# A change to a kernel

A Trainium2 kernel in raw Bass. Each change is traced through the code before it is run; then its result is given, and at the end why.

## The inputs

From the reference program:

~~~python
kernel_name = 'mk_metaformer_d1_conv_nchw128_r4_de9199'
_drawn_inputs = setup_inputs
def setup_inputs(seed: int=0):
    np.random.seed(seed)
    _w = jnp.asarray
    def _rec_inputs():
        import jax
        import jax.numpy as jnp
        _gk = jax.random.key(seed)
        x = -7.109e-05 + 0.9999 * jax.random.normal(jax.random.fold_in(_gk, 1), (8, 32, 64, 64), jnp.float32)
        return x
    x = _rec_inputs()
    def _L0_conv_setup():
        import jax, jax.numpy as jnp
        import numpy as np
        HEADS = 4
        DIM_HEAD = 32
        LN_EPS = 1e-05
        key = jax.random.key(seed)
        k1, k2, k3 = jax.random.split(key, 3)
        B, C, T, F = (8, 32, 64, 64)
        hidden = HEADS * DIM_HEAD
        x = jax.random.normal(k1, (B, C, T, F), dtype=jnp.float32)
        w_qkv = jax.random.normal(k2, (hidden * 3, C), dtype=jnp.float32) * (1.0 / np.sqrt(C))
        b_qkv = jnp.zeros((hidden * 3,), dtype=jnp.float32)
        w_out = jax.random.normal(k3, (C, hidden), dtype=jnp.float32) * (1.0 / np.sqrt(hidden))
        b_out = jnp.zeros((C,), dtype=jnp.float32)
        g_ln = jnp.ones((C,), dtype=jnp.float32)
        return {'x': x, 'w_qkv': w_qkv, 'b_qkv': b_qkv, 'w_out': w_out, 'b_out': b_out, 'g_ln': g_ln}
    _L0_conv_all = _L0_conv_setup()
    _L0_conv_in = {k: v for k, v in _L0_conv_all.items() if k in ('w_qkv', 'b_qkv', 'w_out', 'b_out', 'g_ln')}
    del _L0_conv_all
    def _L0_ffn_setup():
        import jax, jax.numpy as jnp
        import numpy as np
        B, N, D, C, E, K = (8, 2048, 32, 32, 8, 2)
        key = jax.random.key(seed)
        k0, k1, k2 = jax.random.split(key, 3)
        x = jax.random.normal(k0, (B, N, D), dtype=jnp.float32)
        router_w = jax.random.normal(k1, (D, E), dtype=jnp.float32) * 0.05
        router_b = jnp.zeros((E,), dtype=jnp.float32)
        expert_w = jax.random.normal(k2, (E, D, C), dtype=jnp.float32) * (1.0 / np.sqrt(D))
        expert_b = jnp.zeros((E, C), dtype=jnp.float32)
        return {'x': x, 'router_w': router_w, 'router_b': router_b, 'expert_w': expert_w, 'expert_b': expert_b}
    _L0_ffn_all = _L0_ffn_setup()
    _L0_ffn_in = {k: v for k, v in _L0_ffn_all.items() if k in ('router_w', 'router_b', 'expert_w', 'expert_b')}
    del _L0_ffn_all
    return {'x': x, 'L0_conv_w_qkv': _L0_conv_in['w_qkv'], 'L0_conv_b_qkv': _L0_conv_in['b_qkv'], 'L0_conv_w_out': _L0_conv_in['w_out'], 'L0_conv_b_out': _L0_conv_in['b_out'], 'L0_conv_g_ln': _L0_conv_in['g_ln'], 'L0_ffn_router_w': _L0_ffn_in['router_w'], 'L0_ffn_router_b': _L0_ffn_in['router_b'], 'L0_ffn_expert_w': _L0_ffn_in['expert_w'], 'L0_ffn_expert_b': _L0_ffn_in['expert_b']}
def setup_inputs(seed=0):
    import zlib
    import numpy as np
    out = dict(_drawn_inputs(seed))
    spreads = {'L0_conv_b_qkv': (0.0, 2.0),
     'L0_conv_b_out': (0.0, 0.1),
     'L0_conv_g_ln': (1.0, 0.2),
     'L0_ffn_router_b': (0.0, 0.1),
     'L0_ffn_expert_b': (0.0, 0.1)}
    factors = {'L0_conv_w_qkv': 8.0, 'L0_conv_w_out': 8.0}
    for name, (base, spread) in spreads.items():
        noise = np.random.default_rng([zlib.crc32(name.encode()), seed]).standard_normal(out[name].shape)
        drawn = base * np.exp(spread * noise) if base else spread * noise
        out[name] = jnp.asarray(drawn.astype(out[name].dtype))
    for name, factor in factors.items():
        out[name] = (out[name] * factor).astype(out[name].dtype)
    return out
~~~

## The kernel

This version passes the check below. Parts that the changes do not touch are left out, as marked.

~~~python
import concourse.bass as bass
from concourse import mybir
from contextlib import ExitStack
NB, C, N = 8, 32, 4096
HEADS, DH = 4, 32
CH = HEADS * DH
P = 128
G = N // P
J = P // C
T = G // J
E = 8
EPS = 1e-5
EPS_IN = 1e-6
# ... lines 14 to 19 stand in the diff
    ALU, ACT, AX = mybir.AluOpType, mybir.ActivationFunctionType, mybir.AxisListType
    x_v = x.rearrange("b c (j t) f -> b j c (t f)", j=J)
    out_v = out.rearrange("b c (j t) f -> b j c (t f)", j=J)
    ctx = ExitStack()
    with ctx:
        def sb(name, shape, dt=f32):
            return ctx.enter_context(nc.sbuf_tensor(name, shape, dt))
        def sem(name):
            return ctx.enter_context(nc.semaphore(name))
# ... lines 29 to 37 left out
        g_rep = sb("g_rep", [P, C])
        u_mean = sb("u_mean", [C + 1, HEADS])
        maxpick = sb("maxpick", [P, 16, CH], f16)
# ... lines 41 to 60 left out
        wscale = sb("wscale", [P, 3])
        winv = sb("winv", [P, 3])
        ws_q = w_stack[:, 0:CH]
        ws_k = w_stack[:, CH:2 * CH]
        ws_e = w_stack[:, 2 * CH:2 * CH + E * C]
        ws_r = w_stack[:, 2 * CH + E * C:NW]
        x_in = sb("x_in", [P, N // J])
        x_tok = sb("x_tok", [P, 2, G * C])
        LN = (1, 2, 3)
        centered = {k: sb(f"centered{k}", [P, G * C]) for k in LN}
# ... lines 71 to 78 left out
        rstd = {k: sb(f"rstd{k}", [P, G]) for k in LN}
        xhat = sb("xhat", [P, G, C + 1])
        xhat3 = sb("xhat3", [P, G, C])
        parts = {k: sb(f"parts{k}", [P, G, P], f16) for k in (1, 3)}
        stack = {k: sb(f"stack{k}", [P, N], f16) for k in (1, 3)}
# ... lines 84 to 87 left out
        ek = sb("ek", [P, 2, 4, CH])
        gnat = sb("gnat", [P, P])
        grec = sb("grec", [P, 1])
        gtr = sb("gtr", [C + 1, P])
        mix = sb("mix", [P, P])
# ... lines 93 to 95 left out
        qmax_tr = sb("qmax_tr", [P, 2, P], f16)
        eq = sb("eq", [P, 2, 4 * P])
        zrec = sb("zrec", [P, 2, 4, HEADS])
        heads = sb("heads", [P, G, CH])
        pairs = sb("pairs", [P, G, 2 * C])
        scaled = sb("scaled", [P, G * C])
        gained = sb("gained", [P, G * C])
        x2 = sb("x2", [P, G * C])
        logit = sb("logit", [P, G, E])
# ... lines 105 to 109 left out
        gates = sb("gates", [P, G, E])
# ... lines 111 to 114 left out
        gap = sb("gap", [P, G])
        e2 = sb("e2", [P, G])
        den = sb("den", [P, G])
        g1 = sb("g1", [P, G])
        g2 = sb("g2", [P, G])
        gated = sb("gated", [P, 2, E, 4, C])
        y_out = sb("y_out", [P, N // J])
        wide = ctx.enter_context(nc.psum_tensor("wide", [P, 2, 1024], f32))
        narrow = ctx.enter_context(nc.psum_tensor("narrow", [P, 2, 512], f32))
        ctxsum = ctx.enter_context(nc.psum_tensor("ctxsum", [P, 512], f32))
        small = ctx.enter_context(nc.psum_tensor("small", [P, 512], f32))
        loaded = sem("weights_loaded")
        made = sem("constants_made")
        setup_v = sem("setup_vector_steps")
        setup_t = sem("setup_tensor_steps")
        x_loaded = sem("x_loaded")
        stored = sem("stored")
        wide_full, wide_free = sem("wide_full"), sem("wide_free")
        narrow_full, narrow_free = sem("narrow_full"), sem("narrow_free")
        small_full, small_free = sem("small_full"), sem("small_free")
        ctx_free = sem("ctx_free")
        mean_ready = {k: sem(f"mean_ready{k}") for k in (1, 3)}
        center_ready = {k: sem(f"center_ready{k}") for k in LN}
        square_ready = {k: sem(f"square_ready{k}") for k in LN}
        rstd_ready = {k: sem(f"rstd_ready{k}") for k in LN}
        xhat_ready = {k: sem(f"xhat_ready{k}") for k in LN}
        parts_ready = {k: sem(f"parts_ready{k}") for k in (1, 3)}
        kmax_nat_ready = sem("kmax_nat_ready")
        ek_used = sem("ek_used")
        mixz_ready = sem("mixz_ready")
        qmax_nat_ready = sem("qmax_nat_ready")
        x2_ready = sem("x2_ready")
        gap_ready, e2_ready = sem("gap_ready"), sem("e2_ready")
# ... lines 148 to 156 stand in the diff
            def inc(self, ins):
                ins.then_inc(self.s, 1)
                self.n += 1
                return self
# ... lines 161 to 201 stand in the diff
            eng.wait_ge(free, at - slots + 1)
        block = ctx.enter_context(nc.Block())
        @block.sync
        def _(sp):
            def load(b):
                sp.dma_start(x_in[:, :], x_v[bass.ds(b, 1)].rearrange("b j c i -> (b j) c i")).then_inc(x_loaded, 16)
            load(0)
            sp.dma_start(w_nat[:, :, :], w_qkv.rearrange("(s p) c -> p s c", p=P)).then_inc(loaded, 16)
# ... lines 210 to 225 left out
            def store(b):
                sp.wait_ge(y_ready, OUTU * b + OUTU)
                sp.dma_start(out_v[bass.ds(b, 1)].rearrange("b j c i -> (b j) c i"), y_out[:, :]).then_inc(stored, 16)
                sp.wait_ge(stored, 16 * b + 16)
                sp.sem_inc(y_free, 1)
            def load_next(b):
                sp.wait_ge(mean_ready[1], b)
                load(b)
# ... lines 234 to 242 stand in the diff
        def _(pool):
            nc.gpsimd.memset(w_rows[:], 0.0).then_inc(made, 1)
            nc.gpsimd.memset(ones[:], 1.0).then_inc(made, 1)
            nc.gpsimd.memset(maxpick[:], 0.0).then_inc(made, 1)
            nc.gpsimd.memset(qk_nat[:], 0.0).then_inc(made, 1)
            nc.gpsimd.memset(kmax_nat[:], 0.0).then_inc(made, 1)
            nc.gpsimd.memset(gnat[:], 0.0).then_inc(made, 1)
            nc.gpsimd.memset(xhat[:, :, C:C + 1], 1.0).then_inc(made, 1)
# ... lines 251 to 285 left out
            def per_tile(stat):
                return stat[:].unsqueeze(2).broadcast_to([P, G, C])
            def tiles(flat):
                return flat.rearrange("p (g c) -> p g c", c=C)
            def center(k, src, b):
                pool.wait_ge(mean_ready[k], b + 1)
                nc.gpsimd.tensor_tensor(tiles(centered[k][:]), tiles(src), per_tile(nmean[k]),
                                        ALU.add).then_inc(center_ready[k], 1)
# ... lines 294 to 384 stand in the diff
            st = Chain(dve, setup_v, 0)
            dve.wait_ge(loaded, 16 * 15)
            dve.wait_ge(made, 21)
            for r in range(3):
                st.inc(nc.vector.tensor_copy(qk_nat[:, :, C * r:C * r + C], w_nat[:, 0:2, :]))
            for r in (96, 97):
                st.inc(nc.vector.tensor_copy(qk_nat[:, :, r:r + 1], b_nat[:, 0:2].unsqueeze(2)))
# ... lines 392 to 445 left out
            def tiles(flat):
                return flat.rearrange("p (g c) -> p g c", c=C)
            def over_experts(stat):
                return stat[:].unsqueeze(2).broadcast_to([P, G, E])
            def mean(k, c, src):
                c.inc(nc.vector.tensor_reduce(nsum[k][:], tiles(src), AX.X, ALU.add, negate=True))
                c.wait()
                nc.vector.tensor_scalar(nmean[k][:], nsum[k][:], 1.0 / C, None, ALU.mult).then_inc(mean_ready[k], 1)
            def inverse_root(k, c, b, eps):
# ... lines 455 to 472 left out
            def split(k, c, b, src):
                dve.wait_ge(xhat_ready[k], b + 1)
                c.inc(nc.vector.tensor_copy(parts[k][:, :, 0:C], src))
                nc.vector.tensor_copy(parts[k][:, :, 2 * C:3 * C], src).then_inc(parts_ready[k], 1)
                c.wait()
                nc.vector.tensor_tensor(parts[k][:, :, C:2 * C], src, parts[k][:, :, 0:C],
                                        ALU.subtract).then_inc(parts_ready[k], 1)
            def query_max(pos, c, g):
                for u in range(QMAX):
                    dve.wait_ge(wide_full, pos.w + pos.qmax + u + 1)
                    half = u // 2
                    nc.vector.tensor_reduce(nqmax[:, half, 32 * (u % 2):32 * (u % 2) + 32],
                                            wide[:, (pos.qmax + u) % 2, :].rearrange("p (a d) -> p a d", d=DH),
                                            AX.X, ALU.max, negate=True).then_inc(wide_free, 1)
                    if u % 2:
                        dve.wait_ge(wide_free, pos.w + pos.qmax + u + 1)
                        c.inc(nc.vector.tensor_copy(qmax_nat[:, half, 0, :], nqmax[:, half, :]))
# ... lines 490 to 503 stand in the diff
                        heads[:, 4 * u:4 * u + 4, :].rearrange("p t (h c) -> p t h c", h=HEADS),
                        src[:, :, 0:P].rearrange("p t (h c) -> p t h c", h=HEADS),
                        zrec[:, u % 2, :, :].unsqueeze(3).broadcast_to([P, 4, HEADS, C]),
                        ALU.mult).then_inc(wide_free, 1)
            def key_max(pos, c):
                for u in range(KMAX):
                    dve.wait_ge(wide_full, pos.w + pos.kmax + u + 1)
                    nc.vector.tensor_reduce(kmax[:, u:u + 1], wide[:, (pos.kmax + u) % 2, :], AX.X,
                                            ALU.max).then_inc(wide_free, 1)
                dve.wait_ge(wide_free, pos.w + pos.kmax + KMAX)
                c.inc(nc.vector.tensor_reduce(nkmax[:], kmax[:], AX.X, ALU.max, negate=True))
                c.wait()
                c.inc(nc.vector.tensor_copy(kmax_nat[:, 98:99], nkmax[:]))
# ... lines 517 to 522 stand in the diff
            def context(pos, c, f):
                dve.wait_ge(ek_used, KEXP * f + KEXP)
                c.inc(nc.vector.reciprocal(grec[:], ctxsum[:, C:C + 1]))
                c.wait()
                nc.vector.tensor_scalar(gnat[:, 0:C + 1], ctxsum[:, 0:C + 1], grec[:], None, ALU.mult).then_inc(ctx_free, 1)
                dve.wait_ge(small_full, pos.s + pos.gtr + 1)
                nc.vector.tensor_copy(gtr[:], small[0:C + 1, 0:P]).then_inc(small_free, 1)
                dve.wait_ge(small_full, pos.s + pos.mix + 1)
                nc.vector.tensor_tensor(mix[:], small[:, 0:P], ctxscale[:].rearrange("p h c -> p (h c)"),
                                        ALU.mult).then_inc(small_free, 1)
                dve.wait_ge(small_free, pos.s + pos.mix + 1)
                nc.vector.tensor_tensor(mixz[:, 0:P], mix[:], ctxbias[:].rearrange("p h c -> p (h c)"),
                                        ALU.add).then_inc(mixz_ready, 1)
            def route(pos, c):
                dve.wait_ge(small_full, pos.s + pos.logit + 1)
                nc.vector.tensor_copy(logit[:].rearrange("p g e -> p (g e)"), small[:, 0:G * E]).then_inc(small_free, 1)
                dve.wait_ge(small_free, pos.s + pos.logit + 1)
                def step(ins):
# ... lines 541 to 556 left out
            def make_gates(c, h):
                def step(ins):
                    c.inc(ins)
                    c.wait()
                dve.wait_ge(e2_ready, h + 1)
                step(nc.vector.tensor_scalar(den[:], e2[:], 1.0, None, ALU.add))
                step(nc.vector.reciprocal(g1[:], den[:]))
                step(nc.vector.tensor_scalar(g1[:], g1[:], wscale[:, 1:2], None, ALU.mult))
                step(nc.vector.tensor_tensor(g2[:], g1[:], e2[:], ALU.mult))
# ... lines 566 to 615 stand in the diff
            def mm(dst, lhs, rhs, start=True, stop=True):
                return nc.tensor.matmul(dst, lhs, rhs, start=start, stop=stop)
            def tr(dst, src, idt, start=True, stop=True):
                return nc.tensor.matmul(dst, src, idt, is_transpose=True, start=start, stop=stop)
# ... lines 620 to 631 left out
            def to_tokens(pos, f):
                pe.wait_ge(x_loaded, 16 * f + 16)
                for u in range(XT):
                    wait_slot(pe, narrow_free, pos.n + pos.xt + u, 2)
                    for t in range(4):
                        ins = tr(narrow[:, (pos.xt + u) % 2, P * t:P * t + P],
                                 x_in[:, 512 * u + P * t:512 * u + P * t + P], ident[:])
                    ins.then_inc(narrow_full, 1)
            def query_logits_by_token(pos):
                for u in range(QMAX):
                    wait_slot(pe, wide_free, pos.w + pos.qmax + u, 2)
                    for t in range(8):
                        tile = P * (8 * u + t)
                        ins = mm(wide[:, (pos.qmax + u) % 2, P * t:P * t + P], stack[1][:, tile:tile + P], ws_q)
                    ins.then_inc(wide_full, 1)
            def query_max_rows(pos, g):
                for half in range(2):
                    pe.wait_ge(qmax_nat_ready, 2 * g + half + 1)
                    wait_slot(pe, small_free, pos.s + pos.qtr + half, 1)
# ... lines 651 to 677 stand in the diff
                    wait_slot(pe, narrow_free, pos.n + off + u, 2)
                    for t in range(8):
                        ins = tr(narrow[:, (off + u) % 2, P // 2 * t:P // 2 * t + P // 2].bitcast(f16),
                                 parts[k][:, 8 * u + t, :], ident16[:])
                    ins.then_inc(narrow_full, 1)
            def key_logits_by_channel(pos):
                for u in range(KMAX):
                    pe.wait_ge(narrow_free, pos.n + pos.stack1 + u + 1)
                    wait_slot(pe, wide_free, pos.w + pos.kmax + u, 2)
                    for h in range(2):
                        at = 1024 * u + 512 * h
                        ins = mm(wide[:, (pos.kmax + u) % 2, 512 * h:512 * h + 512], ws_k, stack[1][:, at:at + 512])
                    ins.then_inc(wide_full, 1)
            def sum_context(pos, u):
                pe.wait_ge(narrow_free, pos.n + pos.kexp + u + 1)
                for t in range(4):
# ... lines 694 to 705 stand in the diff
                    for t in range(4):
                        tile = P * (4 * u + t)
                        ins = mm(narrow[:, (pos.kexp + u) % 2, P * t:P * t + P], stack[1][:, tile:tile + P], ws_kmax[:])
                    ins.then_inc(narrow_full, 1)
                    if u:
                        sum_context(pos, u - 1)
                sum_context(pos, KEXP - 1)
                pe.wait_ge(ctx_free, f + 1)
                wait_slot(pe, small_free, pos.s + pos.gtr, 1)
                tr(small[:, 0:P], gnat[:, :], ident[:]).then_inc(small_full, 1)
                pe.wait_ge(small_free, pos.s + pos.gtr + 1)
                mm(small[:, 0:P], gtr[:, :], u_mat[:, :]).then_inc(small_full, 1)
            def router(pos):
                pe.wait_ge(narrow_free, pos.n + pos.stack3 + STACK)
                wait_slot(pe, small_free, pos.s + pos.logit, 1)
# ... lines 721 to 766 stand in the diff
def kernel(**inputs):
    import numpy as _np
    import concourse.bacc as _bacc
# ... lines 770 to 781 left out
~~~

## The check

Each version is built for the chip and then run in the instruction-level simulator with its race detector on. The run must end, and the outputs must be finite and agree with the reference within bounds. A version can fail by a data race, a semaphore race, a deadlock, NaN or inf, wrong values, a read of memory that it has not written, or a refusal by the build. The simulator fills memory that was never written with NaN and refuses most reads of bytes that still belong to an earlier tile.

## Change 1, to the kernel above

~~~diff
--- before.py
+++ after.py
@@ -14,6 +14,9 @@
 SCALE = DH ** -0.5
 QMAX, NORM, KMAX, GATE = 4, 8, 4, 8
 QEXP, XT, STACK, KEXP, OUTU = 8, 2, 4, 8, 2
+STEPS = range(QEXP + 4)
+LAG = 4
+AT_STACK3, AT_ROUTE = 2, 3
 SETUP_V = 34
 def build(nc, x, w_qkv, b_qkv, w_out, b_out, g_ln, router_w, router_b, expert_w, expert_b, out):
     f32, f16, u32, i32 = mybir.dt.float32, mybir.dt.float16, mybir.dt.uint32, mybir.dt.int32
@@ -148,9 +151,10 @@
         gated_used = sem("gated_used")
         y_ready = sem("y_ready")
         y_free = sem("y_free")
-        front_v, mid_v, tail_v = sem("front_vector_steps"), sem("middle_vector_steps"), sem("tail_vector_steps")
-        mid_p = sem("middle_pool_steps")
-        FRONT_V, MID_V, TAIL_V = 16, 34, 18
+        ln1_v, kq_v = sem("layernorm1_vector_steps"), sem("key_query_vector_steps")
+        ln23_v, route_v = sem("layernorm23_vector_steps"), sem("route_vector_steps")
+        heads_p, ln2_p = sem("heads_pool_steps"), sem("layernorm2_pool_steps")
+        LN1_V, KQ_V, LN23_V, ROUTE_V = 13, 13, 24, 18
         class Chain:
             def __init__(self, eng, s, base):
                 self.eng, self.s, self.base, self.n = eng, s, base, 0
@@ -161,41 +165,41 @@
             def wait(self):
                 self.eng.wait_ge(self.s, self.base + self.n)
         class Places:
-            def __init__(self, i, front, mid, tail):
+            def __init__(self, i, cur, prev, nxt):
                 if isinstance(i, int):
-                    a, b, c = min(i, NB), min(max(i - 1, 0), NB), max(i - 2, 0)
-                    self.w, self.n, self.s = 4 * a + 12 * b + 8 * c, 14 * a + 8 * b + 6 * c, 3 * a + 2 * b + c
+                    a, b, c = max(min(i + 1, NB), 0), max(min(i, NB), 0), max(i - 1, 0)
+                    self.w, self.n, self.s = 16 * b + 8 * c, 2 * a + 20 * b + 6 * c, 5 * b + c
                 else:
-                    self.w, self.n, self.s = 24 * i - 28, 28 * i - 20, 6 * i - 4
+                    self.w, self.n, self.s = 24 * i - 8, 28 * i - 4, 6 * i - 1
                 w = n = s = 0
-                if front:
-                    self.xt, n = n, n + XT
-                if mid:
-                    self.qmax, w = w, w + QMAX
-                    self.qtr, s = s, s + 2
-                if tail:
-                    self.stack3, n = n, n + STACK
-                    self.logit, s = s, s + 1
-                if mid:
-                    self.qexp, n = n, n + QEXP
-                    self.norm, w = w, w + NORM
-                if tail:
-                    self.gate, w = w, w + GATE
-                    self.out, n = n, n + OUTU
-                if front:
+                if cur:
                     self.stack1, n = n, n + STACK
                     self.kmax, w = w, w + KMAX
-                    self.ktr, s = s, s + 1
+                    self.qmax, w = w, w + QMAX
+                    self.ktr, self.qtr, self.gtr, self.mix, s = 0, 1, 3, 4, 5
                     self.kexp, n = n, n + KEXP
-                    self.gtr, s = s, s + 1
-                    self.mix, s = s, s + 1
+                if nxt:
+                    self.xt, n = n, n + XT
+                self.logit = s
+                self.qexp, self.norm, self.gate, self.out = {}, {}, {}, {}
+                for step in STEPS:
+                    if prev and step == AT_STACK3:
+                        self.stack3, n = n, n + STACK
+                    if cur and step < QEXP:
+                        self.qexp[step], n = n, n + 1
+                    if cur and 0 <= step - 1 < NORM:
+                        self.norm[step - 1], w = w, w + 1
+                    if prev and 0 <= step - LAG < GATE:
+                        self.gate[step - LAG], w = w, w + 1
+                    if prev and step - LAG - 1 in (0, 4):
+                        self.out[(step - LAG - 1) // 4], n = n, n + 1
         def run(engine, iteration):
-            iteration(0, True, False, False)
-            iteration(1, True, True, False)
-            with engine.Fori(2, NB) as i:
+            iteration(-1, False, False, True)
+            iteration(0, True, False, True)
+            with engine.Fori(1, NB - 1) as i:
                 iteration(i, True, True, True)
-            iteration(NB, False, True, True)
-            iteration(NB + 1, False, False, True)
+            iteration(NB - 1, True, True, False)
+            iteration(NB, False, True, False)
         def wait_slot(eng, free, at, slots):
             if isinstance(at, int) and at < slots:
                 return
@@ -234,9 +238,9 @@
             sp.sem_inc(y_free, 1)
             load_next(1)
             load_next(2)
-            with sp.Fori(2, NB - 1) as i:
-                load_next(i + 1)
-                store(i - 2)
+            with sp.Fori(1, NB - 2) as i:
+                load_next(i + 2)
+                store(i - 1)
             for b in range(NB - 3, NB):
                 store(b)
         @block.gpsimd
@@ -294,91 +298,102 @@
             def scale(k, dst, b):
                 pool.wait_ge(rstd_ready[k], b + 1)
                 return nc.gpsimd.tensor_tensor(dst, tiles(centered[k][:]), per_tile(rstd[k]), ALU.mult)
-            def iteration(i, front, mid, tail):
-                f, g, pos = i, i - 1, Places(i, front, mid, tail)
-                if front:
-                    pool.wait_ge(narrow_free, pos.n + pos.xt + XT)
-                    center(1, x_tok[:, f % 2, :], f)
-                    if mid:
-                        pool.wait_ge(ek_used, KEXP * f)
-                    scale(1, xhat[:, :, 0:C], f).then_inc(xhat_ready[1], 1)
-                if mid:
-                    c = Chain(pool, mid_p, 3 * g)
-                    pool.wait_ge(wide_free, pos.w + pos.norm + NORM)
-                    c.inc(nc.gpsimd.tensor_tensor(pairs[:], heads[:, :, 0:2 * C], heads[:, :, 2 * C:4 * C], ALU.add))
+            def sum_heads(pos, c, f, q):
+                pool.wait_ge(wide_free, pos.w + pos.norm[2 * q + 1] + 1)
+                here = slice(8 * q, 8 * q + 8)
+                c.inc(nc.gpsimd.tensor_tensor(pairs[:, here, :], heads[:, here, 0:2 * C], heads[:, here, 2 * C:4 * C],
+                                              ALU.add))
+                c.wait()
+                c.inc(nc.gpsimd.tensor_tensor(tiles(centered[2][:])[:, here, :], pairs[:, here, 0:C],
+                                              pairs[:, here, C:2 * C], ALU.add))
+                c.wait()
+                nc.gpsimd.tensor_tensor(tiles(gained[:])[:, here, :], tiles(centered[2][:])[:, here, :],
+                                        g_rep[:].unsqueeze(1).broadcast_to([P, 8, C]),
+                                        ALU.mult).then_inc(center_ready[2], 1)
+            def iteration(i, cur, prev, nxt):
+                f, g, n, pos = i, i - 1, i + 1, Places(i, cur, prev, nxt)
+                if prev:
+                    c = Chain(pool, ln2_p, g)
+                    pool.wait_ge(rstd_ready[2], g + 1)
+                    c.inc(nc.gpsimd.tensor_tensor(tiles(scaled[:]), tiles(gained[:]), per_tile(rstd[2]), ALU.mult))
                     c.wait()
-                    nc.gpsimd.tensor_tensor(tiles(centered[2][:]), pairs[:, :, 0:C], pairs[:, :, C:2 * C],
-                                            ALU.add).then_inc(center_ready[2], 1)
-                    c.inc(scale(2, tiles(scaled[:]), g))
-                    c.wait()
-                    c.inc(nc.gpsimd.tensor_tensor(tiles(gained[:]), tiles(scaled[:]),
-                                                  g_rep[:].unsqueeze(1).broadcast_to([P, G, C]), ALU.mult))
-                    c.wait()
-                    if tail:
-                        pool.wait_ge(narrow_full, pos.n + pos.out + OUTU)
-                    nc.gpsimd.tensor_tensor(x2[:], gained[:], x_tok[:, g % 2, :], ALU.add).then_inc(x2_ready, 1)
+                    nc.gpsimd.tensor_tensor(x2[:], scaled[:], x_tok[:, g % 2, :], ALU.add).then_inc(x2_ready, 1)
                     pool.wait_ge(x2_ready, g + 1)
                     center(3, x2[:], g)
                     scale(3, xhat3[:], g).then_inc(xhat_ready[3], 1)
+                if nxt:
+                    center(1, x_tok[:, n % 2, :], n)
+                c = Chain(pool, heads_p, 8 * f)
+                if cur:
+                    sum_heads(pos, c, f, 0)
+                    sum_heads(pos, c, f, 1)
+                if nxt:
+                    if cur:
+                        pool.wait_ge(ek_used, KEXP * f + KEXP)
+                    scale(1, xhat[:, :, 0:C], n).then_inc(xhat_ready[1], 1)
+                if cur:
+                    sum_heads(pos, c, f, 2)
+                    sum_heads(pos, c, f, 3)
             run(pool, iteration)
         @block.scalar
         def _(act):
             act.wait_ge(setup_v, SETUP_V)
             def square(k, b):
-                act.wait_ge(center_ready[k], b + 1)
+                act.wait_ge(center_ready[k], 4 * b + 4 if k == 2 else b + 1)
                 nc.scalar.activation(squares[k][:], centered[k][:], ACT.Square).then_inc(square_ready[k], 1)
             def copy_stack(k, pos, off):
                 for u in range(STACK):
                     act.wait_ge(narrow_full, pos.n + off + u + 1)
                     nc.scalar.copy(stack[k][:, 1024 * u:1024 * u + 1024],
                                    narrow[:, (off + u) % 2, :].bitcast(f16)).then_inc(narrow_free, 1)
-            def key_exp(pos, f, units, front_only):
+            def key_exp(pos, f, units):
                 for u in units:
                     act.wait_ge(narrow_full, pos.n + pos.kexp + u + 1)
-                    if not (front_only and u < 2):
+                    if not (isinstance(f, int) and KEXP * f + u < 2):
                         act.wait_ge(ek_used, KEXP * f + u - 1)
                     nc.scalar.activation(ek[:, u % 2, :, :].rearrange("p a b -> p (a b)"),
                                          narrow[:, (pos.kexp + u) % 2, :], ACT.Exp,
                                          scale=wscale[:, 0:1]).then_inc(narrow_free, 1)
-            def iteration(i, front, mid, tail):
-                f, g, h, pos = i, i - 1, i - 2, Places(i, front, mid, tail)
-                if front:
+            def iteration(i, cur, prev, nxt):
+                f, g, n, pos = i, i - 1, i + 1, Places(i, cur, prev, nxt)
+                if prev:
+                    square(2, g)
+                if cur:
+                    copy_stack(1, pos, pos.stack1)
+                    key_exp(pos, f, range(0, 6))
+                if prev:
+                    square(3, g)
+                if cur:
+                    key_exp(pos, f, range(6, KEXP))
+                if nxt:
                     for u in range(XT):
                         act.wait_ge(narrow_full, pos.n + pos.xt + u + 1)
-                        nc.scalar.copy(x_tok[:, f % 2, 512 * u:512 * u + 512],
+                        nc.scalar.copy(x_tok[:, n % 2, 512 * u:512 * u + 512],
                                        narrow[:, (pos.xt + u) % 2, :]).then_inc(narrow_free, 1)
-                if tail:
-                    copy_stack(3, pos, pos.stack3)
-                if front:
-                    square(1, f)
-                if mid:
-                    for u in range(QEXP):
-                        act.wait_ge(narrow_full, pos.n + pos.qexp + u + 1)
+                for step in STEPS:
+                    if prev and step == AT_STACK3:
+                        copy_stack(3, pos, pos.stack3)
+                    if cur and step < QEXP:
+                        u = step
+                        act.wait_ge(narrow_full, pos.n + pos.qexp[u] + 1)
                         if u >= 2:
-                            act.wait_ge(wide_full, pos.w + pos.norm + u - 1)
-                        nc.scalar.activation(eq[:, u % 2, :], narrow[:, (pos.qexp + u) % 2, :], ACT.Exp,
+                            act.wait_ge(wide_full, pos.w + pos.norm[u - 2] + 1)
+                        nc.scalar.activation(eq[:, u % 2, :], narrow[:, pos.qexp[u] % 2, :], ACT.Exp,
                                              scale=wscale[:, 0:1]).then_inc(narrow_free, 1)
-                if tail:
-                    act.wait_ge(gap_ready, h + 1)
-                    nc.scalar.activation(e2[:], gap[:], ACT.Exp, scale=wscale[:, 2:3]).then_inc(e2_ready, 1)
-                    for u in range(OUTU):
-                        act.wait_ge(narrow_full, pos.n + pos.out + u + 1)
+                    if nxt and step == 0:
+                        square(1, n)
+                    if prev and step == LAG - 1:
+                        act.wait_ge(gap_ready, g + 1)
+                        nc.scalar.activation(e2[:], gap[:], ACT.Exp, scale=wscale[:, 2:3]).then_inc(e2_ready, 1)
+                    if prev and step - LAG - 1 in (3, 7) or prev and step == STEPS[-1]:
+                        u = (step - LAG - 1) // 4 if step < STEPS[-1] else 1
+                        act.wait_ge(narrow_full, pos.n + pos.out[u] + 1)
                         if u == 0:
-                            act.wait_ge(y_free, h + 1)
+                            act.wait_ge(y_free, g + 1)
                         nc.scalar.copy(y_out[:, 512 * u:512 * u + 512],
-                                       narrow[:, (pos.out + u) % 2, :]).then_inc(y_ready, 1)
-                        act.wait_ge(y_ready, OUTU * h + u + 1)
+                                       narrow[:, pos.out[u] % 2, :]).then_inc(y_ready, 1)
+                        act.wait_ge(y_ready, OUTU * g + u + 1)
                         act.sem_inc(narrow_free, 1)
-                if front:
-                    copy_stack(1, pos, pos.stack1)
-                if mid:
-                    square(2, g)
-                if front:
-                    key_exp(pos, f, range(0, 4), not mid)
-                if mid:
-                    square(3, g)
-                if front:
-                    key_exp(pos, f, range(4, KEXP), not mid)
             run(act, iteration)
         @block.vector
         def _(dve):
@@ -490,14 +505,15 @@
                         c.wait()
                         nc.vector.tensor_tensor(qmax_nat[:, half, 1, :], nqmax[:, half, :], qmax_nat[:, half, 0, :],
                                                 ALU.subtract).then_inc(qmax_nat_ready, 1)
+            def copy_query_max(pos):
                 for half in range(2):
                     dve.wait_ge(small_full, pos.s + pos.qtr + half + 1)
                     nc.vector.tensor_copy(qmax_tr[:, half, :],
                                           small[:, 0:P // 2].bitcast(f16)).then_inc(small_free, 1)
             def normalise(pos, c, units):
                 for u in units:
-                    dve.wait_ge(wide_full, pos.w + pos.norm + u + 1)
-                    src = wide[:, (pos.norm + u) % 2, :].rearrange("p (t c) -> p t c", t=4)
+                    dve.wait_ge(wide_full, pos.w + pos.norm[u] + 1)
+                    src = wide[:, pos.norm[u] % 2, :].rearrange("p (t c) -> p t c", t=4)
                     c.inc(nc.vector.reciprocal(zrec[:, u % 2, :, :], src[:, :, P:P + HEADS]))
                     c.wait()
                     nc.vector.tensor_tensor(
@@ -517,6 +533,7 @@
                 c.wait()
                 nc.vector.tensor_tensor(kmax_nat[:, 99:100], nkmax[:], kmax_nat[:, 98:99],
                                         ALU.subtract).then_inc(kmax_nat_ready, 1)
+            def weights_with_key_max(pos):
                 dve.wait_ge(small_full, pos.s + pos.ktr + 1)
                 nc.vector.tensor_tensor(ws_kmax[:], ws_k, small[:, 0:P // 2].bitcast(f16),
                                         ALU.add).then_inc(small_free, 1)
@@ -566,50 +583,57 @@
                 step(nc.vector.tensor_tensor(one1[:], one1[:], over_experts(g1), ALU.mult))
                 step(nc.vector.tensor_tensor(one2[:], one2[:], over_experts(g2), ALU.mult))
                 step(nc.vector.tensor_tensor(gates[:], one1[:], one2[:], ALU.add))
-            def gate(pos, g):
-                for u in range(GATE):
-                    dve.wait_ge(wide_full, pos.w + pos.gate + u + 1)
-                    if u >= 2:
-                        dve.wait_ge(gated_used, GATE * g + u - 1)
-                    nc.vector.tensor_tensor(
-                        gated[:, u % 2, :, :, :].rearrange("p e t c -> p t e c"), wide[:, (pos.gate + u) % 2, :].rearrange(
-                            "p (t e c) -> p t e c", t=4, e=E),
-                        gates[:, 4 * u:4 * u + 4, :].unsqueeze(3).broadcast_to([P, 4, E, C]),
-                        ALU.mult).then_inc(wide_free, 1)
-            def iteration(i, front, mid, tail):
-                f, g, h, pos = i, i - 1, i - 2, Places(i, front, mid, tail)
-                cf, cm, ct = Chain(dve, front_v, FRONT_V * f), Chain(dve, mid_v, MID_V * g), Chain(dve, tail_v, TAIL_V * h)
-                if front:
+            def gate(pos, g, u):
+                dve.wait_ge(wide_full, pos.w + pos.gate[u] + 1)
+                if u >= 2:
+                    dve.wait_ge(gated_used, GATE * g + u - 1)
+                nc.vector.tensor_tensor(
+                    gated[:, u % 2, :, :, :].rearrange("p e t c -> p t e c"),
+                    wide[:, pos.gate[u] % 2, :].rearrange("p (t e c) -> p t e c", t=4, e=E),
+                    gates[:, 4 * u:4 * u + 4, :].unsqueeze(3).broadcast_to([P, 4, E, C]),
+                    ALU.mult).then_inc(wide_free, 1)
+            def iteration(i, cur, prev, nxt):
+                f, g, n, pos = i, i - 1, i + 1, Places(i, cur, prev, nxt)
+                c1, ckq = Chain(dve, ln1_v, LN1_V * n), Chain(dve, kq_v, KQ_V * f)
+                c23, cr = Chain(dve, ln23_v, LN23_V * g), Chain(dve, route_v, ROUTE_V * g)
+                if prev:
+                    inverse_root(2, c23, g, EPS)
+                if cur:
+                    key_max(pos, ckq)
+                    weights_with_key_max(pos)
+                    query_max(pos, ckq, f)
+                    copy_query_max(pos)
+                if prev:
+                    dve.wait_ge(x2_ready, g + 1)
+                    mean(3, c23, x2[:])
+                    inverse_root(3, c23, g, EPS)
+                if cur:
+                    context(pos, ckq, f)
+                if nxt:
                     dve.wait_ge(narrow_free, pos.n + pos.xt + XT)
-                    mean(1, cf, x_tok[:, f % 2, :])
-                if mid:
-                    query_max(pos, cm, g)
-                if front:
-                    inverse_root(1, cf, f, EPS_IN)
-                if mid:
-                    normalise(pos, cm, range(0, 2))
-                if tail:
-                    route(pos, ct)
-                if mid:
-                    normalise(pos, cm, range(2, NORM))
-                if tail:
-                    make_gates(ct, h)
-                    gate(pos, h)
-                    assert ct.n == TAIL_V, ct.n
-                if front:
-                    split(1, cf, f, xhat[:, :, 0:C])
-                    key_max(pos, cf)
-                if mid:
-                    inverse_root(2, cm, g, EPS)
-                    dve.wait_ge(x2_ready, g + 1)
-                    mean(3, cm, x2[:])
-                    inverse_root(3, cm, g, EPS)
-                if front:
-                    context(pos, cf, f)
-                    assert cf.n == FRONT_V, cf.n
-                if mid:
-                    split(3, cm, g, xhat3[:])
-                    assert cm.n == MID_V, cm.n
+                    mean(1, c1, x_tok[:, n % 2, :])
+                if prev:
+                    split(3, c23, g, xhat3[:])
+                    assert c23.n == LN23_V, c23.n
+                for step in STEPS:
+                    if cur and 0 <= step - 1 < NORM:
+                        normalise(pos, ckq, (step - 1,))
+                    if nxt and step == 2:
+                        inverse_root(1, c1, n, EPS_IN)
+                    if prev and step == AT_ROUTE:
+                        route(pos, cr)
+                    if prev and step == LAG:
+                        make_gates(cr, g)
+                    if prev and 0 <= step - LAG < GATE:
+                        gate(pos, g, step - LAG)
+                    if nxt and step == LAG + 4:
+                        split(1, c1, n, xhat[:, :, 0:C])
+                if nxt:
+                    assert c1.n == LN1_V, c1.n
+                if cur:
+                    assert ckq.n == KQ_V, ckq.n
+                if prev:
+                    assert cr.n == ROUTE_V, cr.n
             run(dve, iteration)
         @block.tensor
         def _(pe):
@@ -651,27 +675,22 @@
                     tr(small[:, 0:P // 2].bitcast(f16),
                        qmax_nat[:, half, :, :].rearrange("p a b -> p (a b)"), ident16[:]).then_inc(small_full, 1)
             def attend(pos, u):
-                pe.wait_ge(narrow_free, pos.n + pos.qexp + u + 1)
-                wait_slot(pe, wide_free, pos.w + pos.norm + u, 2)
+                pe.wait_ge(narrow_free, pos.n + pos.qexp[u] + 1)
+                wait_slot(pe, wide_free, pos.w + pos.norm[u], 2)
                 for t in range(4):
-                    ins = mm(wide[:, (pos.norm + u) % 2, 256 * t:256 * t + P + HEADS],
+                    ins = mm(wide[:, pos.norm[u] % 2, 256 * t:256 * t + P + HEADS],
                              eq[:, u % 2, P * t:P * t + P], mixz[:, :])
                 ins.then_inc(wide_full, 1)
-            def query_side(pos, g):
-                pe.wait_ge(mixz_ready, g + 1)
-                for u in range(QEXP):
-                    half = u // 4
-                    wait_slot(pe, narrow_free, pos.n + pos.qexp + u, 2)
-                    pe.wait_ge(small_free, pos.s + pos.qtr + half + 1)
-                    slot = (pos.qexp + u) % 2
-                    mm(narrow[:, slot, :], ws_q, stack[1][:, 512 * u:512 * u + 512], stop=False)
-                    for t in range(4):
-                        ins = mm(narrow[:, slot, P * t:P * t + P], maxpick[:, 4 * (u % 4) + t, :],
-                                 qmax_tr[:, half, :], start=False, stop=(t == 3))
-                    ins.then_inc(narrow_full, 1)
-                    if u:
-                        attend(pos, u - 1)
-                attend(pos, QEXP - 1)
+            def query_logits(pos, u):
+                half = u // 4
+                wait_slot(pe, narrow_free, pos.n + pos.qexp[u], 2)
+                pe.wait_ge(small_free, pos.s + pos.qtr + half + 1)
+                slot = pos.qexp[u] % 2
+                mm(narrow[:, slot, :], ws_q, stack[1][:, 512 * u:512 * u + 512], stop=False)
+                for t in range(4):
+                    ins = mm(narrow[:, slot, P * t:P * t + P], maxpick[:, 4 * (u % 4) + t, :],
+                             qmax_tr[:, half, :], start=False, stop=(t == 3))
+                ins.then_inc(narrow_full, 1)
             def make_stack(k, pos, off, b):
                 pe.wait_ge(parts_ready[k], 2 * b + 2)
                 for u in range(STACK):
@@ -694,12 +713,13 @@
                     ins = mm(ctxsum[:, 0:C + 1], ek[:, u % 2, t, :], xhat[:, 4 * u + t, :],
                              start=(u == 0 and t == 0), stop=(u == KEXP - 1 and t == 3))
                 ins.then_inc(ek_used, 1)
-            def key_side(pos, f, front_only):
+            def key_max_row(pos, f):
                 pe.wait_ge(kmax_nat_ready, f + 1)
                 wait_slot(pe, small_free, pos.s + pos.ktr, 1)
                 tr(small[:, 0:P // 2].bitcast(f16), kmax_nat[:, :], ident16[:]).then_inc(small_full, 1)
+            def key_side(pos, f, first):
                 pe.wait_ge(small_free, pos.s + pos.ktr + 1)
-                if not front_only:
+                if not first:
                     pe.wait_ge(ctx_free, f)
                 for u in range(KEXP):
                     wait_slot(pe, narrow_free, pos.n + pos.kexp + u, 2)
@@ -721,46 +741,51 @@
                 for t in range(G):
                     ins = mm(small[:, E * t:E * t + E], stack[3][:, P * t:P * t + P], ws_r)
                 ins.then_inc(small_full, 1)
-            def experts(pos, g):
-                for u in range(GATE + 1):
-                    if u < GATE:
-                        wait_slot(pe, wide_free, pos.w + pos.gate + u, 2)
-                        for t in range(4):
-                            tile = P * (4 * u + t)
-                            ins = mm(wide[:, (pos.gate + u) % 2, 256 * t:256 * t + 256],
-                                     stack[3][:, tile:tile + P], ws_e)
-                        ins.then_inc(wide_full, 1)
-                    if u:
-                        add_experts(pos, g, u - 1)
-            def add_experts(pos, g, v):
-                pe.wait_ge(wide_free, pos.w + pos.gate + v + 1)
+            def experts(pos, u):
+                wait_slot(pe, wide_free, pos.w + pos.gate[u], 2)
+                for t in range(4):
+                    tile = P * (4 * u + t)
+                    ins = mm(wide[:, pos.gate[u] % 2, 256 * t:256 * t + 256], stack[3][:, tile:tile + P], ws_e)
+                ins.then_inc(wide_full, 1)
+            def add_experts(pos, v):
+                pe.wait_ge(wide_free, pos.w + pos.gate[v] + 1)
                 if v % 4 == 0:
-                    wait_slot(pe, narrow_free, pos.n + pos.out + v // 4, 2)
-                dst = narrow[:, (pos.out + v // 4) % 2, P * (v % 4):P * (v % 4) + P]
+                    wait_slot(pe, narrow_free, pos.n + pos.out[v // 4], 2)
+                dst = narrow[:, pos.out[v // 4] % 2, P * (v % 4):P * (v % 4) + P]
                 for e in range(E):
                     ins = tr(dst, gated[:, v % 2, e, :, :].rearrange("p t c -> p (t c)"), ident[:], start=(e == 0), stop=False)
                 ins.then_inc(gated_used, 1)
                 ins = tr(dst, x2[:, P * v:P * v + P], ident[:], start=False, stop=True)
                 if v % 4 == 3:
                     ins.then_inc(narrow_full, 1)
-            def iteration(i, front, mid, tail):
-                f, g, h, pos = i, i - 1, i - 2, Places(i, front, mid, tail)
-                if front:
-                    to_tokens(pos, f)
-                if mid:
-                    query_logits_by_token(pos)
-                    query_max_rows(pos, g)
-                if tail:
-                    make_stack(3, pos, pos.stack3, h)
-                    router(pos)
-                if mid:
-                    query_side(pos, g)
-                if tail:
-                    experts(pos, h)
-                if front:
+            def iteration(i, cur, prev, nxt):
+                f, g, n, pos = i, i - 1, i + 1, Places(i, cur, prev, nxt)
+                if cur:
                     make_stack(1, pos, pos.stack1, f)
                     key_logits_by_channel(pos)
-                    key_side(pos, f, not mid)
+                    query_logits_by_token(pos)
+                    key_max_row(pos, f)
+                    query_max_rows(pos, f)
+                    key_side(pos, f, isinstance(f, int) and f == 0)
+                if nxt:
+                    to_tokens(pos, n)
+                for step in STEPS:
+                    if prev and step == AT_STACK3:
+                        make_stack(3, pos, pos.stack3, g)
+                    if cur and step < QEXP:
+                        query_logits(pos, step)
+                    if prev and step == AT_ROUTE:
+                        router(pos)
+                    if cur and 0 <= step - 1 < NORM:
+                        if step == 1:
+                            pe.wait_ge(mixz_ready, f + 1)
+                        attend(pos, step - 1)
+                    if prev and 0 <= step - LAG < GATE:
+                        experts(pos, step - LAG)
+                    if prev and 0 <= step - LAG - 1 < GATE:
+                        add_experts(pos, step - LAG - 1)
+                if prev:
+                    add_experts(pos, GATE - 1)
             run(pe, iteration)
 _INS = ['x', 'L0_conv_w_qkv', 'L0_conv_b_qkv', 'L0_conv_w_out', 'L0_conv_b_out', 'L0_conv_g_ln',
         'L0_ffn_router_w', 'L0_ffn_router_b', 'L0_ffn_expert_w', 'L0_ffn_expert_b']
~~~

### Trace

1. Hunks in order.
 - Constants STEPS=range(12), LAG, AT_*.
 - Chain semaphores are renamed: ln1_v 13, kq_v 13, ln23_v 24, route_v 18, heads_p, ln2_p.
 - `Places` and `run` are rewritten for iterations -1, 0, 1..NB-2, NB-1, NB.
 - The sp loop bounds move.
 - Pool gains `sum_heads` in quarters, and gained/scaled swap roles.
 - Scalar, vector and tensor iterations are reordered around `for step in STEPS`.
 - Buffers touched: wide, narrow, small, x_tok, xhat, heads, centered, eq, ek, stack, gated, gates, y_out.

2. Do the `Places` bases agree? Per batch wide is 4+4+8+8=24, narrow is 4+8+2+8+4+2=28, small is 6.
 - i=-1: a=0, b=0, c=0, so all bases are 0; xt takes n 0,1.
 - i=0: a=1, b=0, c=0: w=0, n=2, s=0. It uses stack1 2..5, kexp 6..13, xt 14,15, qexp 16..23, ending at 24. w uses kmax 4, qmax 4, norm 8 = 16.
 - i=1: a=2, b=1, c=0: w=16, n=24, s=5. The loop form gives 24-8=16, 28-4=24, 6-1=5.
 - i=7: a=8, b=7, c=6: w=112+48=160, n=16+140+36=192, s=41. The loop form at 7 gives 160, 192, 41.
 - i=8: a=8, b=8, c=7: w=184, n=16+160+42=218, s=47. Iteration 7 without xt uses 26, and 192+26=218.
 The bases close. Slot parity in the loop uses local offsets: bases 24i-8 and 28i-4 are even, and 2, 218, 160, 184 are even.

3. Does small order match? The PE issues ktr 0, qtr 1 and 2, gtr 3, mix 4, then logit 5. The vector engine consumes `weights_with_key_max`, `copy_query_max`, `context`, `route` in that order. With prev but not cur, logit = s = 0, base 47. From i=2 on, `wait_slot(...,1)` on ktr waits for small_free at base, which is the previous logit copy. Mix product needs gtr freed: `small_free, pos.s + pos.gtr + 1`. The order closes.

4. Does PE narrow order match the numbering? PE order is stack1, kexp, xt, then steps. At step 2: stack3 (4), qexp[2]. Later steps: qexp[s], then add_experts(s-5) opening out[0] at step 5 and out[1] at step 9. In `Places`, out at step 5 comes after qexp[5]. Local numbers: stack1 0-3, kexp 4-11, xt 12-13, qexp0,1 = 14,15, stack3 16-19, qexp2..5 = 20..23, out0 = 24, qexp6 = 25, qexp7 = 26, out1 = 27. The total is 28.
 out0 lies in slot 0 and stays open over steps 5 to 8. qexp6 has slot 1; qexp7 has slot 0. `query_logits(7)` at step 7 waits `wait_slot` for narrow_free at base+26-2+1 = base+25, i.e. all 25 units including out0 freed. Out0 is filled only by add_experts(3), which PE issues at step 8, after query_logits(7) in step 7.

5. Can that wait be met by another count? Does narrow_free reach base+25 without out0? Frees come from the scalar engine in program order: stack1, kexp, xt, qexp0,1, stack3, qexp2..5, then at step 6 qexp6, step 7 qexp7, and the out copy at step-5==3, i.e. step 8. Before qexp7, scalar has freed units 0..23 and qexp6: 25 counts. So narrow_free = base+25 is reached by qexp6's free, while out0 is still open. PE passes and writes qexp7 into slot 26%2=0, bank of out0, with `mm(narrow[:, 0, :], ..., start=True)`.

6. Is out0 then truly in slot 0 with partial sums? Add_experts(0) at step 5 and (1) at step 6 write columns 0..255 of `narrow[:, 24 % 2, ...]`. At step 7, `query_logits` overwrites all 512 columns of slot 0. That would destroy columns 0..255 unless local numbering differs. Rechecking `Places`: within step, qexp first, norm, gate, then out. Step 0: 14; 1: 15; 2: stack3 16, qexp2 = 20; 3: 21; 4: 22; 5: qexp 23, out 24; 6: 25; 7: 26; out1 at step 9: 27. The numbering stands.

7. Do PE steps place add_experts as assumed? `if prev and 0 <= step - LAG - 1 < GATE: add_experts(pos, step - LAG - 1)`: step 5 gives v=0, 6 v=1, 7 v=2, 8 v=3. `dst` uses `pos.out[v // 4] % 2` = 0. In step 7 `query_logits(7)` precedes add_experts(2). So columns 0..255 hold qexp7 logits after step 7, and add_experts(2), (3) write columns 256..511 with start=(e==0).

8. What happens between qexp7 and add_experts(2)? PE then attends 6, experts 3, add_experts(2), where narrow_free for v%4=2 has no wait. The scalar Exp of qexp7 reads all 512 columns of slot 0 after narrow_full base+27 while PE writes columns 256..383. Nothing holds PE: its waits are on wide_free and attend(6), which needs `narrow_free, pos.n + pos.qexp[6] + 1` = base+26. The count at that point needs closer look: scalar's frees before qexp7 give 25.

9. Is base+26 then met? Attend(6) at step 7 waits base+25+1=26. Scalar supplies the 26th free by the Exp of qexp7. Its narrow_full wait is base+26+1=27. PE narrow_full increments: 0..23 give 24, qexp6 25, qexp7 26; out0's comes at v==3, step 8. So scalar waits for 27 while PE has issued 26 and stands in attend(6), before step 8.

10. Does anything else raise either semaphore? narrow_full comes from PE only; narrow_free from scalar `.then_inc(narrow_free, 1)` and `act.sem_inc(narrow_free, 1)`, with out0's at step 8 after qexp7. The printed consumers on vector only wait. Earlier, qexp6: scalar waits narrow_full base+26, while PE after query_logits(6) has given 25. PE in step 6 does attend(5), waiting narrow_free base+24: qexp5 supplies it. Then experts(2), add_experts(1); step 7 query_logits(7) waits narrow_free base+25, which is the Exp of qexp6. Scalar's qexp6 waits for narrow_full base+25+1 = 26, but PE has issued only 25 until query_logits(7) or out0 completes. This is an earlier cycle, in step 6/7, correcting step 5: qexp7 is never written.

11. Is a first trip affected? i=-1 and i=0 have no prev, so no out units. The first cycle is i=1. Base 24: scalar waits narrow_full >= 50. PE increments before: 24 + 24 + 1 = 49, and it stands at narrow_free >= 49 for query_logits(7). Scalar has freed 24+24=48. Neither moves.

12. Other places. heads quarter waits norm[2q+1] on wide_free: wide interleaves norm and gate, and vector frees in number order, norm(step-1) then gate(step-4), so these agree. Chain counts of vector rest partly on left-out helpers. y_out waits keep the old shape. gained is rewritten in `sum_heads` after x2 in pool order. These do not come before the cycle.

13. Forecast: the out0 unit is numbered before qexp6 but is filled after qexp7, while full and free are plain counts. At i=1 PE and scalar wait on each other on every schedule, with PE at 49 frees needed and scalar at 50 fulls needed. A hang is expected.

Verdict before the run: it deadlocks (chance of passing: 4 in 100).

### Result

The version deadlocked.

~~~text
DeadlockException: Deadlock detected!
simulate(): machine quiescent with 60 timeline(s) still parked — deadlock:
  core 0 I-158: parked on SemWait { wait: SyncWait { sync_type: semaphore, id: 113, ant_name: Some("mean_ready1"), wait_mode: sem_ge_imm, wait_value: Some(2), wait_reg: None }, receive_overhead_ns: 35 }
  core 0 I-1784: parked on SemWait { wait: SyncWait { sync_type: semaphore, id: 107, ant_name: Some("wide_free"), wait_mode: sem_ge_imm, wait_value: Some(5), wait_reg: None }, receive_overhead_ns: 29 }
[cut]
~~~

## Trying a fix

The message, cut after two waits, stops in iteration 0, before the trace's cycle. `wide_free` 5 is the tensor engine's `wait_slot` in `query_logits_by_token`: slot 4+2, less 2, plus 1. `key_max` has given 4. The change makes the vector engine run `weights_with_key_max` before `query_max`; it waits for `small_full` 1, but `key_max_row` comes after all four query units. `mean_ready1` 2 is `load_next(2)`, waiting on the vector engine's later mean. The repair can drain the query units first; swapping the two vector calls keeps the tensor order and the split helpers. Steps 10 and 11 hold and are mended too: `out[0]` must be numbered and opened after `qexp[7]`, so `LAG + 1` must reach 7. `LAG = 6` needs `STEPS` of length `LAG + GATE`.

~~~diff
--- before.py
+++ after.py
@@ -15,6 +15,6 @@
 QMAX, NORM, KMAX, GATE = 4, 8, 4, 8
 QEXP, XT, STACK, KEXP, OUTU = 8, 2, 4, 8, 2
-STEPS = range(QEXP + 4)
-LAG = 4
+LAG = 6
+STEPS = range(LAG + GATE)
 AT_STACK3, AT_ROUTE = 2, 3
 SETUP_V = 34
@@ -601,6 +601,6 @@
                 if cur:
                     key_max(pos, ckq)
+                    query_max(pos, ckq, f)
                     weights_with_key_max(pos)
-                    query_max(pos, ckq, f)
                     copy_query_max(pos)
                 if prev:
~~~

`query_max` now frees units 4 to 7 before the vector engine waits for the key row. In the steps, `qexp[7]` is local 25, `out[0]` 26 and `out[1]` 27, so fills and frees follow the numbers and the total stays 28. The last gate falls in step 13 and its add stays after the loop. Chain totals do not move. The risk is a hidden race in left-out helpers or the longer step schedule; the printed waits look ordered. Chance of passing: 85 in 100.

The patched version passed the check.

The pass confirms that both patched places hold together; neither hunk was run alone, so that `LAG = 6` was needed rests on the count, and no chip ran the version. The patch cures both cycles. It gives up overlap: gate shares steps 6 to 8 with norm instead of 4 to 8. "must be numbered and opened after `qexp[7]`" holds only while out units take slots and counts of `narrow`; a bank that is idle in those steps, with full and free counts of its own, would also avoid the cycle. The tensors `wide`, `narrow`, `ctxsum` and `small` already fill all eight PSUM banks, so such a bank would have to be shared with one of them under its own waits.

## Why change 1 failed

An engine's waits run in its program order, so a cycle of waits never clears. Before the change, `key_side` issued the ktr transpose straight after the key logits, with no query logits between them.

A chip would hang as well: the cycle is in the program's own waits, and the Trainium skill's page on debugging hangs names an unsatisfiable set of semaphore waits as a usual kernel-level cause.

The trace in hindsight. The forecast of a hang was right, but by another cause than the reported one. Step 13 decided it, on a cycle at i=1 that the run never reached.

Step 3, "The order closes", holds only for the numbering within `small`; as a finding that the handoff cannot stall it is false, because it left out the query units that the tensor engine issues before ktr. Step 11, "The first cycle is i=1", is false: it is i=0. The fix section's "Steps 10 and 11 hold" is therefore true only of the counts of the second cycle. Step 12 compared only norm and gate on `wide`, and its "These do not come before the cycle" left kmax and qmax untested.

Steps 5 to 9 let qexp6 be freed and qexp7 be written; step 10 withdrew this. The final counts recompute: 49 fulls against 50, 48 frees against 49. That second cycle is read from the code alone; no run reached it. The patched version lacks it, since out0 is there numbered, opened and filled after qexp7.

To carry over. When a change puts new work on a buffer with a limited number of slots ahead of a handoff on another semaphore, run both engines' orders together on the first iteration that has that work, since matching numbers within each buffer do not exclude a cycle across two buffers.
